# A change to a kernel

A Trainium2 kernel in Tile for eight cores. Each change is traced through the code before it is run; then its result is given, and at the end why.

## The inputs

From the reference program:

~~~python
kernel_name = 'mk_adaln_d1_jaxref_r8_904135'
~~~

The reference program's inputs, by name, type and shape, before any split over the cores:

~~~text
L0_attn_x: bfloat16 [4, 1024, 128]
L0_attn_W1: bfloat16 [128, 256]
L0_attn_b1: bfloat16 [256]
L0_attn_W2: bfloat16 [128, 256]
L0_attn_b2: bfloat16 [256]
L0_attn_conv_w: bfloat16 [256, 4]
L0_attn_conv_b: bfloat16 [256]
L0_attn_A_log: bfloat16 [256, 16]
L0_attn_x_proj_w: bfloat16 [256, 96]
L0_attn_dt_proj_w: bfloat16 [64, 256]
L0_attn_dt_proj_b: bfloat16 [256]
L0_attn_D_skip: bfloat16 [256]
L0_attn_Wo: bfloat16 [256, 128]
L0_attn_bo: bfloat16 [128]
L0_ffn_router_w: bfloat16 [8, 128]
L0_ffn_gate_w: bfloat16 [8, 352, 128]
L0_ffn_up_w: bfloat16 [8, 352, 128]
L0_ffn_down_w: bfloat16 [8, 128, 352]
L0_c: bfloat16 [4, 128]
L0_wmod: bfloat16 [128, 768]
~~~

## The kernel

This version passes the check below.

~~~python
import ml_dtypes
import numpy as np
from concourse import bass, mybir
from concourse.libnrt import PhysicalAddress, get_dma_mask_from_physical, logical_to_physical_core_id
BF = mybir.dt.bfloat16
F32 = mybir.dt.float32
F16 = mybir.dt.float16
OP = mybir.AluOpType
AF = mybir.ActivationFunctionType
GROUP = [list(range(8))]
DIRECT = 1
def input_shard_spec():
    batch = ("core_a", "core_b")
    every = ("core_a", "core_b", "hbm")
    return {
        "L0_attn_x": (batch, None, None),
        "L0_c": (batch, None),
        "L0_attn_W2": (None, "hbm"),
        "L0_attn_b2": ("hbm",),
        "L0_attn_A_log": ("hbm", None),
        "L0_attn_dt_proj_b": ("hbm",),
        "L0_attn_D_skip": ("hbm",),
        "L0_attn_dt_proj_w": (None, "hbm"),
        "L0_ffn_gate_w": (every, None, None),
        "L0_ffn_up_w": (every, None, None),
        "L0_ffn_down_w": (every, None, None),
    }
def some_engines(mask, n, skip=0):
    e = [i for i in range(16) if mask >> i & 1]
    return sum(1 << i for i in e[skip:skip + n])
def kernel(tc, ins, outs):
    nc = tc.nc
    V, S, G, P = nc.vector, nc.scalar, nc.gpsimd, nc.tensor
    inp = {k.replace("L0_attn_", "").replace("L0_ffn_", "").replace("L0_", ""): v for k, v in ins.items()}
    out = outs[0]
    bf = ml_dtypes.bfloat16
    eye = np.eye(128, dtype=np.float32)
    zst = np.zeros((128, 56), np.float32)
    zst[np.arange(128), 24 + np.arange(128) // 16] = 1
    k_eye = nc.inline_tensor(eye.astype(bf), "k_eye")
    k_small = nc.inline_tensor(np.concatenate([np.full((128, 128), 0.125), zst], 1).astype(bf), "k_small")
    with (
        tc.sbuf_pool(name="one", bufs=1) as one,
        tc.sbuf_pool(name="rot", bufs=4) as rot,
        tc.sbuf_pool(name="two", bufs=2) as two,
        tc.sbuf_pool(name="deep", bufs=6) as deep,
        tc.psum_pool(name="pm", bufs=3) as pm,
        tc.psum_pool(name="pb", bufs=1) as pb,
        tc.psum_pool(name="py", bufs=1) as py,
    ):
        def sb(shape, name, dt=BF):
            return one.tile(shape, dt, name=name)
        def ps2():
            return pm.tile([128, 2, 512], F32, name="mm")
        def ps():
            return ps2()[:, 0]
        warm = sb([128, 512], "warm")
        V.memset(warm[:], 0.0)
        pwarm = py.tile([128, 512], F32, name="y")
        def keep_warm(n):
            for _ in range(n):
                P.matmul(pwarm[:], lhsT=warm[:, 0:128], rhs=warm[:], start=True, stop=True)
        recv = [sb([128, 2, 256], f"recv{c}") for c in range(2)]
        gat = [sb([128, 2, 4, 2, 128], f"gat{c}") for c in range(2)]
        wmine = sb([128, 1088], "wmine")
        wall = sb([128, 8, 1088], "wall")
        for c in range(2):
            V.memset(gat[c][:].rearrange("p a b h f -> p (a b h f)").bitcast(F32), 0.0)
        V.memset(wmine[:, 960:1088], 0.0)
        with tc.collective(replica_groups=GROUP, shared_outs=[recv[0][:], recv[1][:], gat[0][:], gat[1][:], wall[:]], sems=5) as cc, \
                tc.manual_schedule(engines={mybir.EngineType.Activation, mybir.EngineType.PE, mybir.EngineType.DVE}):
            sems = cc.sems
            S.preload_act_table_set("natural_log_exp_and_others")
            xt = sb([128, 8, 128], "xt")
            x = inp["x"][0]
            for c in range(2):
                nc.sync.dma_start(xt[:, 4 * c:4 * c + 4], x[512 * c:512 * c + 512].rearrange("(p j) f -> p j f", j=4))
                if c == 0:
                    wmod = sb([128, 768], "wmod")
                    nc.sync.dma_start(wmod[:, 0:256], inp["wmod"][:, 0:256])
            ccol = sb([128, 1], "ccol")
            S.dma_start(ccol[:], inp["c"].rearrange("o d -> d o"))
            ident = sb([128, 128], "ident")
            S.dma_start(ident[:], k_eye[:])
            cwr = sb([1, 1024], "cwr")
            S.dma_start(cwr[:], inp["conv_w"].rearrange("d k -> (d k)").unsqueeze(0))
            W1 = sb([128, 2, 128], "W1")
            G.dma_start(W1[:], inp["W1"].rearrange("p (h d) -> p h d", h=2))
            alog = sb([128, 16], "alog")
            G.dma_start(alog[:], inp["A_log"][:, :])
            colb = sb([128, 8], "colb")
            cwd = sb([128, 2, 4], "cwd")
            nc.sync.dma_start(cwd[:], inp["conv_w"].rearrange("(h p) k -> p h k", h=2))
            nc.sync.dma_start(colb[:, 0:2], inp["b1"].rearrange("(h p) -> p h", h=2))
            nc.sync.dma_start(colb[:, 2:4], inp["conv_b"].rearrange("(h p) -> p h", h=2))
            wx = sb([128, 2, 96], "wx")
            nc.sync.dma_start(wx[:], inp["x_proj_w"].rearrange("(h p) c -> p h c", h=2))
            dtw = sb([64, 128], "dtw")
            nc.sync.dma_start(dtw[:], inp["dt_proj_w"][:, :])
            nc.sync.dma_start(colb[:, 5:6], inp["dt_proj_b"][:].unsqueeze(1))
            ksm = sb([128, 184], "ksm")
            nc.sync.dma_start(ksm[:], k_small[:])
            one8, zsel = ksm[:, 0:128], ksm[:, 128:184]
            W2 = sb([128, 128], "W2")
            nc.sync.dma_start(W2[:], inp["W2"][:, :])
            nc.sync.dma_start(colb[:, 4:5], inp["b2"][:].unsqueeze(1))
            nc.sync.dma_start(colb[:, 6:7], inp["D_skip"][:].unsqueeze(1))
            nc.sync.dma_start(wmod[:, 256:768], inp["wmod"][:, 256:768])
            gw = sb([88, 4, 128], "gw")
            uw = sb([88, 4, 128], "uw")
            dw = sb([128, 352], "dw")
            nc.sync.dma_start(gw[:], inp["gate_w"][0].rearrange("(t p) h -> p t h", p=88))
            nc.sync.dma_start(uw[:], inp["up_w"][0].rearrange("(t p) h -> p t h", p=88))
            nc.sync.dma_start(dw[:], inp["down_w"][0])
            rw = sb([8, 128], "rw")
            nc.sync.dma_start(rw[:], inp["router_w"][:, :])
            Wo = sb([128, 2, 128], "Wo")
            nc.sync.dma_start(Wo[:], inp["Wo"].rearrange("(h p) f -> p h f", p=128))
            bob = sb([128, 128], "bob")
            nc.sync.dma_start(bob[:], inp["bo"][:].unsqueeze(0).broadcast_to([128, 128]))
            own = (nc.sync.partition_id() & 1) * 128
            xres = sb([128, 4, 128], "xres")
            nc.sync.dma_start(xres[:], x.rearrange("(a p two) f -> p a (two f)", two=2, p=128)[:, :, bass.ds(own, 128)])
            half_v = nc.vector.partition_id() & 1
            half_p = nc.tensor.partition_id() & 1
            cst = sb([128, 4], "cst", F32)
            V.memset(cst[:, 0:1], 1e-5)
            V.memset(cst[:, 1:2], 1e-19)
            V.memset(cst[:, 2:3], 1.0)
            mhalf = sb([128, 4], "mhalf", F32)
            V.memset(mhalf[:], -0.5)
            eps5, eps19, onec = cst[:, 0:1], cst[:, 1:2], cst[:, 2:3]
            onesr = sb([1, 128], "onesr")
            V.memset(onesr[:], 1.0)
            hTe = sb([128, 514], "hTe")
            hTo = sb([128, 514], "hTo")
            for t in (hTe, hTo):
                V.memset(t[:, 0:2], 0.0)
            hb = sb([128, 8, 2, 514], "hb")
            G.memset(hb[:, :, :, 0:1], 0.0)
            L1 = sb([128, 2048], "L1")
            LA = sb([128, 2048], "LA")
            A = sb([128, 16], "A")
            Ae = sb([128, 16], "Ae", F32)
            L1v, LAv = L1[:].rearrange("p (a n) -> p a n", n=16), LA[:].rearrange("p (a n) -> p a n", n=16)
            for z in range(2):
                G.tensor_copy(L1v[:, z * 64:z * 64 + 64], ident[:, z * 64:z * 64 + 64].unsqueeze(2).broadcast_to([128, 64, 16]))
            sc = sb([128, 4], "sc", F32)
            schl = sb([128, 2], "schl")
            mods = sb([128, 8], "mods", F32)
            sa, ca1, sbm, cb1, gac, gbc = (mods[:, i:i + 1] for i in range(6))
            def silu_c():
                V.tensor_scalar(sc[:, 1:2], sc[:, 0:1], scalar1=1.0, scalar2=None, op0=OP.add)
                yield
                V.reciprocal(sc[:, 2:3], sc[:, 1:2])
                yield
                V.tensor_mul(sc[:, 3:4], sc[:, 2:3], ccol[:])
                yield
                V.tensor_copy(schl[:, 0:1], sc[:, 3:4])
                yield
                V.tensor_sub(schl[:, 1:2], sc[:, 3:4], schl[:, 0:1])
            def modcol(cols_):
                pmod = ps()
                for q, j in enumerate(cols_):
                    for z in range(2):
                        P.matmul(pmod[:, q:q + 1], lhsT=wmod[:, j * 128:(j + 1) * 128], rhs=schl[:, z:z + 1], start=(q == 0 and z == 0), stop=(z == 1), skip_group_check=True)
                return pmod
            st1 = sb([128, 8, 6], "st1", F32)
            mv1 = sb([128, 8, 2], "mv1", F32)
            rs1 = sb([128, 8], "rs1", F32)
            xh = sb([128, 8, 128], "xh")
            def stats(c, fill=()):
                fill = iter(fill)
                for j in range(c * 4, c * 4 + 4):
                    V.bn_stats(st1[:, j], xt[:, j])
                    next(fill, None)
                for j in range(c * 4, c * 4 + 4):
                    V.bn_aggr(mv1[:, j], st1[:, j])
                    next(fill, None)
                sl = slice(c * 4, c * 4 + 4)
                if c == 0:
                    S.activation(rs1[:, sl], mv1[:, sl, 1], AF.Ln, bias=eps5)
                    S.activation(rs1[:, sl], rs1[:, sl], AF.Exp, scale=-0.5)
                else:
                    G.tensor_scalar(rs1[:, sl], mv1[:, sl, 1], scalar1=1e-5, scalar2=None, op0=OP.add)
                    G.tensor_tensor(rs1[:, sl], rs1[:, sl], mhalf[:], op=OP.pow)
            def norm(c):
                for j in range(c * 4, c * 4 + 4):
                    V.tensor_scalar(xh[:, j], xt[:, j], scalar1=mv1[:, j, 0:1], scalar2=rs1[:, j:j + 1], op0=OP.subtract, op1=OP.mult)
            def streams(c):
                pt = ps()
                ptb = pt.bitcast(BF)
                for j in range(4):
                    P.transpose(ptb[:, j * 128:(j + 1) * 128], xh[:, c * 4 + j], ident[:])
                pv = ptb[:, 0:512].rearrange("d (a b p) -> d b a p", a=2, b=2)
                for par, dst in enumerate((hTe, hTo)):
                    dv = dst[:, 2 + 256 * c:258 + 256 * c].rearrange("d (p a) -> d a p", a=2)
                    if par == 0 or c == 1:
                        V.tensor_scalar(dv, pv[:, par], scalar1=ca1, scalar2=sa, op0=OP.mult, op1=OP.add)
                    else:
                        S.activation(dv, pv[:, par], AF.Identity, bias=sa, scale=ca1)
            W1k = sb([128, 2, 4, 128], "W1k")
            def w1k_rows():
                pc = ps2()
                for h in range(2):
                    P.matmul(pc[:, h], lhsT=onesr[:], rhs=cwr[:, h * 512:(h + 1) * 512], start=True, stop=True)
                return pc[:, 0], pc[:, 1]
            def w1k(h, pc):
                V.tensor_mul(W1k[:, h], pc.rearrange("p (d k) -> p k d", k=4), W1[:, h].unsqueeze(1).broadcast_to([128, 4, 128]))
            cols = sb([128, 8], "cols", F32)
            bc = sb([128, 2, 4], "bc", F32)
            fix = sb([128, 2, 3], "fix", F32)
            fixb = sb([128, 2, 4], "fixb")
            ub = sb([128, 2], "ub", F32)
            def bias_cols():
                V.tensor_mul(bc[:], cwd[:], colb[:, 0:2].unsqueeze(2).broadcast_to([128, 2, 4]))
                V.tensor_scalar(fix[:, :, 1], bc[:, :, 0], scalar1=-1.0, scalar2=None, op0=OP.mult)
                V.tensor_sub(fix[:, :, 2], fix[:, :, 1], bc[:, :, 1])
                V.tensor_add(ub[:], colb[:, 2:4], bc[:, :, 3])
                V.tensor_sub(fix[:, :, 0], fix[:, :, 2], bc[:, :, 2])
                V.tensor_sub(ub[:], ub[:], fix[:, :, 0])
                V.tensor_copy(fixb[:, :, 0:3], fix[:])
            b2c, dtb, Dc = cols[:, 4:5], cols[:, 5:6], cols[:, 6:7]
            diagD = sb([128, 128], "diagD")
            def late_cols():
                G.tensor_copy(cols[:, 4:7], colb[:, 4:7])
                G.tensor_scalar(diagD[:], ident[:], scalar1=Dc, scalar2=None, op0=OP.mult)
            def la_piece(z):
                (V if z == 0 else G).tensor_mul(LAv[:, z * 32:z * 32 + 32], L1v[:, z * 32:z * 32 + 32], A[:].unsqueeze(1).broadcast_to([128, 32, 16]))
            wxt = sb([64, 2, 128], "wxt")
            weff = sb([128, 2, 128], "weff")
            wbc = sb([128, 2, 2, 8, 16], "wbc")
            def fold_a():
                pt = ps()
                ptb = pt.bitcast(BF)
                for h in range(2):
                    P.transpose(ptb[0:64, h * 128:(h + 1) * 128], wx[:, h, 0:64], ident[:])
                V.tensor_copy(wxt[:], ptb[0:64, 0:256].rearrange("p (h f) -> p h f", h=2))
            def fold_b():
                pt = ps()
                for h in range(2):
                    P.matmul(pt[:, h * 128:(h + 1) * 128], lhsT=wxt[:, h], rhs=dtw[:], start=(h == 0), stop=True, skip_group_check=True)
                V.tensor_copy(weff[:], pt[:, 0:256].rearrange("p (h f) -> p h f", h=2))
            for h in range(2):
                G.tensor_copy(wbc[:, h], wx[:, h, 64:96].rearrange("p (b n) -> p b n", b=2).unsqueeze(2).broadcast_to([128, 2, 8, 16]))
            U = [sb([128, 2, 512], f"U{c}") for c in range(2)]
            gt = [sb([128, 512], f"gt{c}") for c in range(2)]
            D = [sb([128, 512], f"D{c}") for c in range(2)]
            ds_ = [sb([128, 256], f"ds{c}") for c in range(2)]
            du_ = [sb([128, 512], f"du{c}") for c in range(2)]
            lnd = [sb([128, 256], f"lnd{c}", F16) for c in range(2)]
            dup = [sb([128, 8, 2, 256], f"dup{c}") for c in range(2)]
            BC = [sb([128, 2, 2, 256], f"BC{c}") for c in range(2)]
            ve = [sb([128, 256], f"ve{c}") for c in range(2)]
            yg = [sb([128, 2, 256], f"yg{c}") for c in range(2)]
            taps = (((hTo, 2), (hTe, 1), (hTo, 1), (hTe, 0)), ((hTe, 1), (hTo, 1), (hTe, 0), (hTo, 0)))
            def conv(c, h):
                pu = ps()
                for par in range(2):
                    for k, (src, sh) in enumerate(taps[par]):
                        o = 2 + 256 * c - sh
                        P.matmul(pu[:, par * 256:par * 256 + 256], lhsT=W1k[:, h, k], rhs=src[:, o:o + 256], start=(par == 0 and k == 0), stop=(c == 1 and k == 3), skip_group_check=True)
                if c == 0:
                    P.matmul(pu[:, 0:2], lhsT=ident[:], rhs=fixb[:, h, 0:2], start=False, stop=True, skip_group_check=True)
                    P.matmul(pu[:, 256:257], lhsT=ident[:], rhs=fixb[:, h, 2:3], start=False, stop=True, skip_group_check=True)
                S.activation(U[c][:, h], pu, AF.Sigmoid, bias=ub[:, h:h + 1])
            def gates(c):
                pu = ps()
                for par, src in enumerate((hTe, hTo)):
                    P.matmul(pu[:, par * 256:par * 256 + 256], lhsT=W2[:], rhs=src[:, 2 + 256 * c:258 + 256 * c], start=(par == 0), stop=True, skip_group_check=True)
                S.activation(gt[c][:], pu, AF.Sigmoid, bias=b2c)
            def project(lhs, c, pz):
                for h in range(2):
                    P.matmul(pz, lhsT=lhs(h), rhs=U[c][:, h], start=(h == 0), stop=(h == 1))
            def front(c):
                pz = ps()
                project(lambda h: weff[:, h], c, pz)
                pbc = ps2()
                project(lambda h: wbc[:, h, 0], c, pbc[:, 0])
                project(lambda h: wbc[:, h, 1], c, pbc[:, 1])
                if c == 0:
                    keep_warm(9)
                m = two.tile([128, 512], F32, name="sm")
                V.tensor_scalar(m[:], pz, scalar1=dtb, scalar2=40.0, op0=OP.add, op1=OP.min)
                S.activation(m[:], m[:], AF.Exp)
                S.activation(m[:], m[:], AF.Ln, bias=onec)
                (V.tensor_copy if c == 0 else S.copy)(BC[c][:].rearrange("p a b t -> p b a t"), pbc[:].rearrange("p b (a t) -> p b a t", a=2))
                yield
                V.scalar_tensor_tensor(D[c][:], in0=pz, scalar=dtb, in1=m[:], op0=OP.add, op1=OP.max)
                V.tensor_add(ds_[c][:], D[c][:, 0:256], D[c][:, 256:512])
                V.tensor_mul(du_[c][:], D[c][:], U[c][:, bass.ds(half_v, 1), :].squeeze(1))
                for q in range(DIRECT if c == 0 else 0, 8):
                    for j in range(2):
                        i = q + 8 * j
                        nc.sync.dma_start(dup[c][:, q, j], du_[c][8 * i:8 * i + 8, 256:512].unsqueeze(1).broadcast_to([8, 16, 256]))
            def skip_terms(c):
                bcp = two.tile([128, 256], BF, name="bcp")
                V.tensor_mul(bcp[:], BC[c][:, 0, 0], BC[c][:, 0, 1])
                pc = ps()
                P.matmul(pc[:, 0:256], lhsT=one8, rhs=bcp[:], start=True, stop=True)
                yield
                V.tensor_mul(ve[c][:], du_[c][:, 0:256], pc[:, 0:256])
            def unit_front(c, q):
                a2 = deep.tile([128, 2, 256], F32, name="a2")
                gae = deep.tile([128, 2, 2, 256], BF, name="gae")
                direct = c == 0 and q < DIRECT
                if q == 0:
                    S.activation(lnd[c][:], du_[c][:, 0:256], AF.Ln, bias=eps19)
                def select(pp, lo, terms):
                    for ti, (L, rhs) in enumerate(terms):
                        for j in range(2):
                            g0 = 64 * j
                            lt = slice((q + 8 * j) * 128, (q + 8 * j + 1) * 128)
                            P.matmul(pp[:, j, lo:lo + 256], lhsT=L[g0:g0 + 64, lt], rhs=rhs[g0:g0 + 64], start=(lo == 0 and ti == 0), stop=(ti == len(terms) - 1), skip_group_check=True)
                py_, px = ps2(), ps2()
                if direct:
                    select(px, 0, ((L1, du_[c][:, 256:512]),))
                    S.copy(dup[c][:, q], px[:, :, 0:256])
                    px = ps2()
                select(py_, 0, ((LA, D[c][:, 256:512]), (L1, lnd[c][:])))
                S.activation(gae[:, 0], py_[:, :, 0:256], AF.Exp)
                select(px, 0, ((LA, ds_[c][:]),))
                select(px, 256, ((LA, D[c][:, 0:256]),))
                S.activation(a2[:], px[:, :, 0:256], AF.Exp)
                S.activation(gae[:, 1], px[:, :, 256:512], AF.Exp)
                return a2, gae
            def bcast(ap):
                return ap.unsqueeze(1).broadcast_to([128, 2, 256])
            def unit_mul(c, q, a2, gae):
                bb = rot.tile([128, 2, 256], BF, name="bb")
                ge = rot.tile([128, 2, 2, 256], BF, name="ge")
                (G if q % 2 else V).tensor_mul(bb[:], dup[c][:, q], bcast(BC[c][:, 1, 0]))
                V.tensor_mul(ge[:], gae[:], BC[c][:, 0].unsqueeze(2).broadcast_to([128, 2, 2, 256]))
                return bb, ge
            def unit_b(bb, ge):
                b2 = pb.tile([128, 512], F32, name="b2")
                for z in range(2):
                    P.matmul(b2[:], lhsT=ident[:], rhs=(ge[:, 0] if z else bb[:]).rearrange("p j t -> p (j t)"), start=(z == 0), stop=(z == 1))
                return b2
            def unit_scan(c, q, a2, ge, b2):
                hc = rot.tile([128, 2, 2, 256], BF, name="hc")
                for j in range(2):
                    init = 0.0 if c == 0 else hb[:, q, j, 256:257]
                    V.tensor_tensor_scan(hb[:, q, j, 256 * c + 1:256 * c + 257], a2[:, j], b2[:, j * 256:(j + 1) * 256], init, OP.mult, OP.add)
                G.tensor_mul(hc[:, 1], hb[:, q, :, 256 * c + 1:256 * c + 257], bcast(BC[c][:, 1, 1]))
                V.tensor_mul(hc[:, 0], hb[:, q, :, 256 * c:256 * c + 256], ge[:, 1])
                return hc
            def unit_y(c, q, hc, ypsum):
                for j in range(2):
                    o = 32 * (q // 4) + 64 * j
                    z0 = 24 - 8 * (q % 4)
                    P.matmul(ypsum[o:o + 32, :], lhsT=zsel[:, z0:z0 + 32], rhs=hc[:, :, j], start=(q % 4 == 0), stop=False, skip_group_check=True)
            def finish_y(c, ypsum):
                P.matmul(ypsum[:], lhsT=diagD[:], rhs=U[c][:, bass.ds(half_p, 1), :].squeeze(1), start=False, stop=False, skip_group_check=True)
                P.matmul(ypsum[:, 0:256], lhsT=ident[:], rhs=ve[c][:], start=False, stop=True, skip_group_check=True)
                V.tensor_mul(yg[c][:].rearrange("p a t -> p (a t)"), ypsum[:], gt[c][:])
            def exchange(c):
                for arm in tc.SwitchCoreId([mybir.EngineType.Pool], n=128):
                    ph = arm.pa.phys
                    rank = arm.logical % 8
                    base = arm.logical - rank
                    tr = []
                    for j in (0, 1):
                        d = logical_to_physical_core_id(base + (rank & ~1) + j, 0, trn_type="TRN2")
                        pa = PhysicalAddress.from_phys(d)
                        m = get_dma_mask_from_physical(ph, d)
                        tr.append(bass.RemoteDMATransfer(dma_engine_mask=some_engines(m, 8, 8 * j), srcs=[yg[c][:, j]], dsts=[bass.Dst(recv[c][:, rank & 1, :], rid=pa.rid, pnc=pa.pnc, write_sem=sems[c].sem)], alu_op=bass.HOSTGEN_ALU_COPY))
                    cc.remote_dma_fused(tr)
                cc.wait_inc(sems[c], 16, acquire=[recv[c][:]])
            gab = sb([128, 2, 128], "gab", F32)
            gWo = sb([128, 2, 128], "gWo")
            xr2 = sb([128, 4, 128], "xr2", F32)
            gbo = sb([128, 128], "gbo", F32)
            onesq = sb([128, 128], "onesq", F32)
            dg = sb([128, 2, 128], "dg", F32)
            idf = sb([128, 128], "idf", F32)
            def clamp():
                G.tensor_copy(idf[:], ident[:])
                G.memset(onesq[:], 1.0)
                pmod = modcol((3, 4, 2, 5))
                yield
                V.tensor_copy(mods[:, 2:3], pmod[:, 0:1])
                V.tensor_scalar(mods[:, 3:4], pmod[:, 1:2], scalar1=1.0, scalar2=None, op0=OP.add)
                raw = sb([128, 2], "graw", F32)
                sg = sb([128, 2], "gsgn", F32)
                V.tensor_copy(raw[:], pmod[:, 2:4])
                V.tensor_scalar(sg[:], raw[:], scalar1=0.0, scalar2=2.0, op0=OP.is_ge, op1=OP.mult)
                V.scalar_tensor_tensor(raw[:], in0=raw[:], scalar=-1.0, in1=raw[:], op0=OP.mult, op1=OP.max)
                V.tensor_scalar(raw[:], raw[:], scalar1=0.25, scalar2=None, op0=OP.max)
                V.scalar_tensor_tensor(mods[:, 4:6], in0=sg[:], scalar=-1.0, in1=raw[:], op0=OP.add, op1=OP.mult)
                for z in range(2):
                    G.tensor_scalar(dg[:, z], idf[:], scalar1=mods[:, 4 + z:5 + z], scalar2=None, op0=OP.mult)
                yield
                pg = ps()
                P.matmul(pg[:, 0:256], lhsT=onesq[:], rhs=dg[:].rearrange("p a f -> p (a f)"), start=True, stop=True)
                S.copy(gab[:].rearrange("p a f -> p (a f)"), pg[:, 0:256])
                G.tensor_mul(gWo[:], Wo[:], gab[:, 0].unsqueeze(1).broadcast_to([128, 2, 128]))
                G.tensor_mul(gbo[:], bob[:], gab[:, 0])
                G.tensor_add(xr2[:], xres[:], gbo[:].unsqueeze(1).broadcast_to([128, 4, 128]))
            rwT = sb([128, 8], "rwT", F32)
            def expert_weights():
                pt = ps()
                ptb = pt.bitcast(BF)
                for a, w in enumerate((gw, uw)):
                    for t in range(4):
                        P.transpose(ptb[:, a * 352 + t * 88:a * 352 + t * 88 + 88], w[:, t], ident[0:88, 0:88])
                S.copy(wmine[:, 0:704], ptb[:, 0:704])
                pt = ps()
                ptb = pt.bitcast(BF)
                for t, n in enumerate((128, 128, 96)):
                    P.transpose(ptb[0:n, t * 128:(t + 1) * 128], dw[:, t * 128:t * 128 + n], ident[:])
                P.transpose(ptb[:, 384:392], rw[:], ident[0:8, 0:8])
                S.copy(wmine[:, 704:960], ptb[:, 0:256])
                S.copy(wmine[0:96, 960:1088], ptb[0:96, 256:384])
                S.copy(rwT[:], ptb[:, 384:392])
                inc = cc.remote_dma_broadcast_einops(wall[:], wmine[:], remote_sem=sems[4], repeat="R p f -> S p R f")
                cc.wait_inc(sems[4], inc, acquire=[wall[:]])
            x2 = [sb([128, 2, 128], f"x2{c}", F32) for c in range(2)]
            h2T = [sb([128, 256], f"h2T{c}") for c in range(2)]
            xw = [sb([128, 8, 256], f"xw{c}") for c in range(2)]
            def router(c):
                po = ps()
                for tt in range(2):
                    for h in range(2):
                        P.matmul(po[:, tt * 128:(tt + 1) * 128], lhsT=recv[c][:, h, tt * 128:(tt + 1) * 128], rhs=gWo[:, h], start=(tt == 0 and h == 0), stop=(h == 1), skip_group_check=True)
                yield
                V.tensor_add(x2[c][:], po[:, 0:256].rearrange("p (a f) -> p a f", a=2), xr2[:, 2 * c:2 * c + 2])
                st = rot.tile([128, 2, 6], F32, name="st2")
                mv = rot.tile([128, 2, 2], F32, name="mv2")
                rs = rot.tile([128, 2], F32, name="rs2")
                for tt in range(2):
                    V.bn_stats(st[:, tt], x2[c][:, tt])
                    V.bn_aggr(mv[:, tt], st[:, tt])
                G.tensor_scalar(rs[:], mv[:, :, 1], scalar1=1e-5, scalar2=None, op0=OP.add)
                G.tensor_tensor(rs[:], rs[:], mhalf[:, 0:2], op=OP.pow)
                yield
                xn = two.tile([128, 2, 128], F32, name="xn")
                for tt in range(2):
                    V.tensor_scalar(xn[:, tt], x2[c][:, tt], scalar1=mv[:, tt, 0:1], scalar2=rs[:, tt:tt + 1], op0=OP.subtract, op1=OP.mult)
                yield
                pt = ps()
                for tt in range(2):
                    P.transpose(pt[:, tt * 128:(tt + 1) * 128], xn[:, tt], idf[:])
                yield
                h2f = two.tile([128, 256], F32, name="h2f")
                V.tensor_scalar(h2f[:], pt[:, 0:256], scalar1=cb1, scalar2=sbm, op0=OP.mult, op1=OP.add)
                V.tensor_copy(h2T[c][:], h2f[:])
                yield
                pl = ps()
                for tt in range(2):
                    P.matmul(pl[:, tt * 8:(tt + 1) * 8], lhsT=h2f[:, tt * 128:(tt + 1) * 128], rhs=rwT[:], start=(tt == 0), stop=True, skip_group_check=True)
                yield
                l = rot.tile([128, 2, 8], F32, name="lg")
                mx = rot.tile([128, 2, 8], F32, name="mx")
                e = rot.tile([128, 2, 8], F32, name="e")
                sm = rot.tile([128, 2, 1], F32, name="smx")
                wk = rot.tile([128, 2, 8], BF, name="wk")
                V.tensor_copy(l[:], pl[:, 0:16].rearrange("p (a f) -> p a f", a=2))
                for tt in range(2):
                    V.max(mx[:, tt], l[:, tt])
                V.tensor_sub(e[:], l[:], mx[:, :, 0:1].broadcast_to([128, 2, 8]))
                yield
                if c == 0:
                    S.activation(e[:], e[:], AF.Exp)
                else:
                    th = rot.tile([128, 2, 8], F32, name="th")
                    S.activation(th[:], e[:], AF.Tanh, scale=0.5)
                    V.tensor_scalar(e[:], th[:], scalar1=-1.0, scalar2=1.0, op0=OP.mult, op1=OP.add)
                    V.reciprocal(e[:], e[:])
                    V.scalar_tensor_tensor(e[:], in0=th[:], scalar=1.0, in1=e[:], op0=OP.add, op1=OP.mult)
                yield
                V.reduce_sum(sm[:], e[:], axis=mybir.AxisListType.X)
                V.reciprocal(sm[:], sm[:])
                for tt in range(2):
                    V.scalar_tensor_tensor(e[:, tt], in0=l[:, tt], scalar=mx[:, tt, 1:2], in1=e[:, tt], op0=OP.is_ge, op1=OP.mult)
                    V.tensor_scalar(wk[:, tt], e[:, tt], scalar1=sm[:, tt], scalar2=None, op0=OP.mult)
                yield
                for ep in range(4):
                    pw = ps()
                    for z in range(2):
                        for tt in range(2):
                            P.matmul(pw[:, z * 256 + tt * 128:z * 256 + (tt + 1) * 128], lhsT=wk[:, tt, 2 * ep + z:2 * ep + z + 1].broadcast_to([128, 128]), rhs=ident[:], start=(z == 0 and tt == 0), stop=True, skip_group_check=True)
                    ws = two.tile([128, 2, 256], BF, name="ws")
                    S.copy(ws[:].rearrange("p a f -> p (a f)"), pw)
                    V.tensor_mul(xw[c][:, 2 * ep:2 * ep + 2], ws[:], h2T[c][:].unsqueeze(1).broadcast_to([128, 2, 256]))
            def moe(c):
                acc = py.tile([128, 512], F32, name="y")
                units = [((e, 0), (e, 1)) for e in range(8)]
                units = [u for e in range(0, 8, 2) for u in (units[e], units[e + 1], ((e, 2), (e + 1, 2)))]
                def down(u, n, hm, first):
                    for j, (e, t) in enumerate(u):
                        for tt in range(2):
                            P.matmul(acc[:, tt * 128:(tt + 1) * 128], lhsT=hm[0:n, j * 256 + tt * 128:j * 256 + (tt + 1) * 128], rhs=wall[0:n, e, 704 + t * 128:832 + t * 128], start=(first and j == 0 and tt == 0), stop=False, skip_group_check=True)
                queue = []
                for ui, u in enumerate(units):
                    yield
                    n = 96 if u[0][1] == 2 else 128
                    gu = ps2()
                    gp, up = gu[:, 0], gu[:, 1]
                    for base, pp, rhs in ((0, gp, lambda e: h2T[c][:]), (352, up, lambda e: xw[c][:, e])):
                        for j, (e, t) in enumerate(u):
                            P.matmul(pp[0:n, j * 256:(j + 1) * 256], lhsT=wall[:, e, base + t * 128:base + t * 128 + n], rhs=rhs(e), start=(j == 0), stop=True, skip_group_check=True)
                    sg = rot.tile([128, 512], BF, name="sg")
                    S.activation(sg[0:n], gp[0:n], AF.Silu)
                    hm = rot.tile([128, 512], BF, name="hm")
                    if ui % 3 == 2:
                        us = two.tile([128, 512], BF, name="us")
                        S.copy(us[0:n], up[0:n])
                        V.tensor_mul(hm[0:n], sg[0:n], us[0:n])
                    else:
                        V.tensor_mul(hm[0:n], sg[0:n], up[0:n])
                    queue.append((u, n, hm, ui == 0))
                    if len(queue) > 2:
                        down(*queue.pop(0))
                for a in queue:
                    down(*a)
                fin = two.tile([128, 2, 128], BF, name="fin")
                f32 = two.tile([128, 2, 128], F32, name="fin32")
                V.tensor_mul(f32[:], acc[:, 0:256].rearrange("p (a f) -> p a f", a=2), gab[:, 1].unsqueeze(1).broadcast_to([128, 2, 128]))
                V.tensor_add(fin[:], f32[:], x2[c][:])
                for arm in tc.SwitchCoreId([mybir.EngineType.Pool], n=512):
                    ph = arm.pa.phys
                    rank = arm.logical % 8
                    base = arm.logical - rank
                    d = logical_to_physical_core_id(base, arm.node_id_4, trn_type="TRN2")
                    pa = PhysicalAddress.from_phys(d)
                    m = get_dma_mask_from_physical(ph, d)
                    cc.remote_dma_fused([
                        bass.RemoteDMATransfer(dma_engine_mask=some_engines(m, 4, 4 * tt), srcs=[fin[:, tt]], dsts=[bass.Dst(gat[c][:, tt, rank // 2, rank % 2, :], rid=pa.rid, pnc=pa.pnc, write_sem=sems[2 + c].sem)], alu_op=bass.HOSTGEN_ALU_COPY)
                        for tt in range(2)
                    ])
                    if rank == 0:
                        cc.wait_inc(sems[2 + c], 64, acquire=[gat[c][:]])
                o = out.rearrange("b (c a p h) f -> c p a b (h f)", c=2, a=2, p=128, h=2)[c]
                for tt in range(2):
                    nc.sync.dma_start(out=o[:, tt], in_=gat[c][:, tt].rearrange("p b h f -> p b (h f)"))
            S.activation(sc[:, 0:1], ccol[:], AF.Exp, scale=-1.0)
            keep_warm(6)
            stats(0, silu_c())
            S.activation(Ae[:], alog[:], AF.Exp)
            S.preload_act_table_set("sigmoid_and_others")
            G.tensor_scalar(A[:], Ae[:], scalar1=-1.0, scalar2=-3e38, op0=OP.mult, op1=OP.max)
            pmod = modcol((0, 1))
            rows = w1k_rows()
            keep_warm(3)
            norm(0)
            V.tensor_copy(mods[:, 0:1], pmod[:, 0:1])
            V.tensor_scalar(mods[:, 1:2], pmod[:, 1:2], scalar1=1.0, scalar2=None, op0=OP.add)
            w1k(0, rows[0])
            streams(0)
            w1k(1, rows[1])
            bias_cols()
            late_cols()
            fold_a()
            keep_warm(2)
            stats(1)
            conv(0, 0)
            fold_b()
            for z in range(4):
                la_piece(z)
            conv(0, 1)
            S.preload_act_table_set("natural_log_exp_and_others")
            cl = clamp()
            next(cl)
            next(cl)
            f0 = front(0)
            next(f0)
            list(f0)
            norm(1)
            units = [(c, q) for c in range(2) for q in range(8)]
            fr, md = {}, {}
            yp = [py.tile([128, 512], F32, name="y")]
            r0 = router(0)
            def conv_b():
                conv(1, 0)
                conv(1, 1)
            plan = {0: [0], 1: [1], 2: [2, 3], 3: [4], 4: [5, 6], 5: [7]}
            for i in range(8, 16):
                plan.setdefault(i if i < 10 else i - 1 if i < 13 else i - 2, []).append(i)
            f1, k0, k1 = front(1), skip_terms(0), skip_terms(1)
            extra = {
                2: [lambda: streams(1), lambda: next(k0)],
                3: [lambda: list(k0), lambda: list(cl)],
                5: [lambda: S.preload_act_table_set("sigmoid_and_others"), conv_b],
                6: [lambda: gates(0), lambda: gates(1), lambda: S.preload_act_table_set("natural_log_exp_and_others")],
                7: [lambda: next(f1)],
                9: [lambda: next(k1)],
                10: [expert_weights, lambda: list(k1)],
                13: [lambda: (next(r0), next(r0))],
                14: [lambda: (next(r0), next(r0))],
                15: [lambda: (next(r0), next(r0))],
                16: [lambda: (next(r0), next(r0))],
                17: [lambda: list(r0)],
            }
            bbs, b2s, hcs = {}, {}, {}
            for st in range(16 + 3):
                if 0 <= st - 2 < 16:
                    b2s[st - 2] = unit_b(*bbs[st - 2])
                if 0 <= st - 3 < 16:
                    c, q = units[st - 3]
                    unit_y(c, q, hcs[st - 3], yp[c])
                if st == 8:
                    list(f1)
                for i in plan.get(st, ()):
                    fr[i] = unit_front(*units[i])
                if st == 2:
                    hcs[0] = unit_scan(*units[0], fr[0][0], bbs[0][1], b2s[0])
                if 0 <= st - 1 < 16:
                    bbs[st - 1] = unit_mul(*units[st - 1], *fr[st - 1])
                if 0 < st - 2 < 16:
                    i = st - 2
                    hcs[i] = unit_scan(*units[i], fr[i][0], bbs[i][1], b2s[i])
                if st - 3 in (7, 15):
                    finish_y(c, yp[c])
                    exchange(c)
                    if c == 0:
                        yp.append(py.tile([128, 512], F32, name="y"))
                for fn in extra.get(st, ()):
                    fn()
            S.preload_act_table_set("silu_and_others")
            m0, r1, m1 = moe(0), router(1), moe(1)
            done = False
            n = 0
            for _ in m0:
                n += 1
                if n > 5:
                    next(r1, None)
            list(r1)
            list(m1)
~~~

## The check

Each version is built for the chip and then run in the instruction-level simulator with its race detector on. The run must end, and the outputs must be finite and agree with the reference within bounds. A version can fail by a data race, a semaphore race, a deadlock, NaN or inf, wrong values, a read of memory that it has not written, or a refusal by the build. The simulator fills memory that was never written with NaN and refuses most reads of bytes that still belong to an earlier tile. Tile gives a tile its slot at its first write; tiles of one tag take their slots in the order in which the code first writes them, while other ready work may be reordered; a deadlock over slots is found when the kernel is built.

## Change 1, to the kernel above

~~~diff
--- before.py
+++ after.py
@@ -57,9 +57,10 @@
         warm = sb([128, 512], "warm")
         V.memset(warm[:], 0.0)
         pwarm = py.tile([128, 512], F32, name="y")
-        def keep_warm(n):
+        def keep_warm(n, late=False):
+            dst = ps() if late else pwarm[:]
             for _ in range(n):
-                P.matmul(pwarm[:], lhsT=warm[:, 0:128], rhs=warm[:], start=True, stop=True)
+                P.matmul(dst, lhsT=warm[:, 0:128], rhs=warm[:], start=True, stop=True)
         recv = [sb([128, 2, 256], f"recv{c}") for c in range(2)]
         gat = [sb([128, 2, 4, 2, 128], f"gat{c}") for c in range(2)]
         wmine = sb([128, 1088], "wmine")
@@ -419,7 +420,8 @@
             h2T = [sb([128, 256], f"h2T{c}") for c in range(2)]
             xw = [sb([128, 8, 256], f"xw{c}") for c in range(2)]
             def router(c):
-                po = ps()
+                rps = ps if c == 0 else lambda: pb.tile([128, 512], F32, name="b2")
+                po = rps()
                 for tt in range(2):
                     for h in range(2):
                         P.matmul(po[:, tt * 128:(tt + 1) * 128], lhsT=recv[c][:, h, tt * 128:(tt + 1) * 128], rhs=gWo[:, h], start=(tt == 0 and h == 0), stop=(h == 1), skip_group_check=True)
@@ -438,7 +440,7 @@
                 for tt in range(2):
                     V.tensor_scalar(xn[:, tt], x2[c][:, tt], scalar1=mv[:, tt, 0:1], scalar2=rs[:, tt:tt + 1], op0=OP.subtract, op1=OP.mult)
                 yield
-                pt = ps()
+                pt = rps()
                 for tt in range(2):
                     P.transpose(pt[:, tt * 128:(tt + 1) * 128], xn[:, tt], idf[:])
                 yield
@@ -446,7 +448,7 @@
                 V.tensor_scalar(h2f[:], pt[:, 0:256], scalar1=cb1, scalar2=sbm, op0=OP.mult, op1=OP.add)
                 V.tensor_copy(h2T[c][:], h2f[:])
                 yield
-                pl = ps()
+                pl = rps()
                 for tt in range(2):
                     P.matmul(pl[:, tt * 8:(tt + 1) * 8], lhsT=h2f[:, tt * 128:(tt + 1) * 128], rhs=rwT[:], start=(tt == 0), stop=True, skip_group_check=True)
                 yield
@@ -476,44 +478,50 @@
                     V.tensor_scalar(wk[:, tt], e[:, tt], scalar1=sm[:, tt], scalar2=None, op0=OP.mult)
                 yield
                 for ep in range(4):
+                    if ep:
+                        yield
                     pw = ps()
                     for z in range(2):
                         for tt in range(2):
                             P.matmul(pw[:, z * 256 + tt * 128:z * 256 + (tt + 1) * 128], lhsT=wk[:, tt, 2 * ep + z:2 * ep + z + 1].broadcast_to([128, 128]), rhs=ident[:], start=(z == 0 and tt == 0), stop=True, skip_group_check=True)
-                    ws = two.tile([128, 2, 256], BF, name="ws")
+                    ws = rot.tile([128, 2, 256], BF, name="bb")
                     S.copy(ws[:].rearrange("p a f -> p (a f)"), pw)
                     V.tensor_mul(xw[c][:, 2 * ep:2 * ep + 2], ws[:], h2T[c][:].unsqueeze(1).broadcast_to([128, 2, 256]))
-            def moe(c):
-                acc = py.tile([128, 512], F32, name="y")
-                units = [((e, 0), (e, 1)) for e in range(8)]
-                units = [u for e in range(0, 8, 2) for u in (units[e], units[e + 1], ((e, 2), (e + 1, 2)))]
-                def down(u, n, hm, first):
-                    for j, (e, t) in enumerate(u):
-                        for tt in range(2):
-                            P.matmul(acc[:, tt * 128:(tt + 1) * 128], lhsT=hm[0:n, j * 256 + tt * 128:j * 256 + (tt + 1) * 128], rhs=wall[0:n, e, 704 + t * 128:832 + t * 128], start=(first and j == 0 and tt == 0), stop=False, skip_group_check=True)
-                queue = []
-                for ui, u in enumerate(units):
-                    yield
-                    n = 96 if u[0][1] == 2 else 128
-                    gu = ps2()
-                    gp, up = gu[:, 0], gu[:, 1]
-                    for base, pp, rhs in ((0, gp, lambda e: h2T[c][:]), (352, up, lambda e: xw[c][:, e])):
-                        for j, (e, t) in enumerate(u):
-                            P.matmul(pp[0:n, j * 256:(j + 1) * 256], lhsT=wall[:, e, base + t * 128:base + t * 128 + n], rhs=rhs(e), start=(j == 0), stop=True, skip_group_check=True)
-                    sg = rot.tile([128, 512], BF, name="sg")
-                    S.activation(sg[0:n], gp[0:n], AF.Silu)
-                    hm = rot.tile([128, 512], BF, name="hm")
-                    if ui % 3 == 2:
-                        us = two.tile([128, 512], BF, name="us")
-                        S.copy(us[0:n], up[0:n])
-                        V.tensor_mul(hm[0:n], sg[0:n], us[0:n])
-                    else:
-                        V.tensor_mul(hm[0:n], sg[0:n], up[0:n])
-                    queue.append((u, n, hm, ui == 0))
-                    if len(queue) > 2:
-                        down(*queue.pop(0))
-                for a in queue:
-                    down(*a)
+            quads = [[(e, 0), (e, 1), (e + 1, 0), (e + 1, 1)] for e in range(0, 8, 2)]
+            groups = [quads[0], quads[1], [(e, 2) for e in range(4)], quads[2], quads[3], [(e, 2) for e in range(4, 8)]]
+            sgs, hms, accs = {}, {}, {}
+            def half_matmuls(tile, k, base, rhs):
+                n = 96 if k % 3 == 2 else 128
+                for j, (e, t) in enumerate(groups[k]):
+                    P.matmul(tile[0:n, j // 2, (j % 2) * 256:(j % 2) * 256 + 256], lhsT=wall[:, e, base + t * 128:base + t * 128 + n], rhs=rhs(e), start=(j % 2 == 0), stop=True, skip_group_check=True)
+                return n
+            def moe_g(c, k):
+                gp = ps2()
+                n = half_matmuls(gp, k, 0, lambda e: h2T[c][:])
+                sg = deep.tile([128, 2, 512], BF, name="gae")
+                S.activation(sg[0:n], gp[0:n], AF.Silu)
+                sgs[c, k] = sg
+            def moe_u(c, k, via=False):
+                up = ps2()
+                n = half_matmuls(up, k, 352, lambda e: xw[c][:, e])
+                hm = rot.tile([128, 2, 512], BF, name="ge")
+                if via:
+                    us = rot.tile([128, 2, 512], BF, name="hc")
+                    S.copy(us[0:n], up[0:n])
+                    up = us
+                V.tensor_mul(hm[0:n], sgs[c, k][0:n], up[0:n])
+                hms[c, k] = hm
+            def moe_down(c, k):
+                if k == 0:
+                    accs[c] = py.tile([128, 512], F32, name="y")
+                acc, hm = accs[c], hms[c, k]
+                n = 96 if k % 3 == 2 else 128
+                for j, (e, t) in enumerate(groups[k]):
+                    for tt in range(2):
+                        o = (j % 2) * 256 + tt * 128
+                        P.matmul(acc[:, tt * 128:(tt + 1) * 128], lhsT=hm[0:n, j // 2, o:o + 128], rhs=wall[0:n, e, 704 + t * 128:832 + t * 128], start=(k == 0 and j == 0 and tt == 0), stop=False, skip_group_check=True)
+            def moe_out(c):
+                acc = accs[c]
                 fin = two.tile([128, 2, 128], BF, name="fin")
                 f32 = two.tile([128, 2, 128], F32, name="fin32")
                 V.tensor_mul(f32[:], acc[:, 0:256].rearrange("p (a f) -> p a f", a=2), gab[:, 1].unsqueeze(1).broadcast_to([128, 2, 128]))
@@ -586,11 +594,19 @@
                 7: [lambda: next(f1)],
                 9: [lambda: next(k1)],
                 10: [expert_weights, lambda: list(k1)],
-                13: [lambda: (next(r0), next(r0))],
-                14: [lambda: (next(r0), next(r0))],
-                15: [lambda: (next(r0), next(r0))],
-                16: [lambda: (next(r0), next(r0))],
-                17: [lambda: list(r0)],
+                12: [lambda: next(r0)],
+                13: [lambda: next(r0)],
+                14: [lambda: next(r0)],
+                15: [lambda: next(r0)],
+                16: [lambda: next(r0)],
+            }
+            mids = {
+                12: [lambda: next(r0)],
+                14: [lambda: next(r0)],
+                15: [lambda: next(r0)],
+                16: [lambda: next(r0), lambda: S.preload_act_table_set("silu_and_others"), lambda: moe_g(0, 0), lambda: keep_warm(2, True)],
+                17: [lambda: moe_g(0, 1), lambda: next(r0), lambda: next(r0)],
+                18: [lambda: moe_g(0, 2), lambda: next(r0), lambda: next(r0, None)],
             }
             bbs, b2s, hcs = {}, {}, {}
             for st in range(16 + 3):
@@ -603,6 +619,8 @@
                     list(f1)
                 for i in plan.get(st, ()):
                     fr[i] = unit_front(*units[i])
+                for fn in mids.get(st, ()):
+                    fn()
                 if st == 2:
                     hcs[0] = unit_scan(*units[0], fr[0][0], bbs[0][1], b2s[0])
                 if 0 <= st - 1 < 16:
@@ -617,13 +635,41 @@
                         yp.append(py.tile([128, 512], F32, name="y"))
                 for fn in extra.get(st, ()):
                     fn()
-            S.preload_act_table_set("silu_and_others")
-            m0, r1, m1 = moe(0), router(1), moe(1)
-            done = False
-            n = 0
-            for _ in m0:
-                n += 1
-                if n > 5:
-                    next(r1, None)
+            r1 = router(1)
+            moe_g(0, 3)
+            moe_u(0, 0)
+            moe_g(0, 4)
+            moe_u(0, 1)
+            moe_down(0, 0)
+            moe_g(0, 5)
+            moe_u(0, 2)
+            moe_down(0, 1)
+            moe_u(0, 3)
+            moe_down(0, 2)
+            next(r1)
+            next(r1)
+            moe_u(0, 4)
+            next(r1)
+            next(r1)
+            moe_down(0, 3)
+            next(r1)
+            next(r1)
+            moe_u(0, 5)
+            moe_g(1, 0)
+            moe_down(0, 4)
+            next(r1)
+            moe_g(1, 1)
+            moe_down(0, 5)
+            next(r1)
+            moe_out(0)
+            next(r1)
+            moe_g(1, 2)
             list(r1)
-            list(m1)
+            for k in range(6):
+                moe_u(1, k, via=k % 2 == 1)
+                if k + 3 < 6:
+                    moe_g(1, k + 3)
+                if k > 0:
+                    moe_down(1, k - 1)
+            moe_down(1, 5)
+            moe_out(1)
~~~

### Trace

1. Hunks in diff order.
 - `keep_warm(n, late=False)`: the target becomes a fresh `ps()` tile (tag `mm`) when late, else `pwarm`.
 - `router`: for c=1, `po`, `pt` and `pl` come from pool `pb`, tag `b2`, one bank.
 - `router` tail: a yield before ep 1, 2 and 3; `ws` moves from `two` to `rot` tag `bb`.
 - `moe` is split into `moe_g`, `moe_u`, `moe_down`, `moe_out`: four (e,t) pairs per group, two-bank `mm` tiles, SBUF tags `gae` (6 slots), `ge` (4), `hc` (4), and `y` for the accumulator.
 - `extra` and the new `mids`: new places for `next(r0)`, the silu preload, `moe_g(0,0..2)` and `keep_warm(2, True)`.
 - Tail: an explicit order replaces the generator loop.

2. Late `keep_warm`. `ps` is defined before `keep_warm` is called. At st 16, `yp[1]` occupies the only `y` slot, so `pwarm` would be unusable; the late form writes an `mm` tile instead. Nobody reads it, but both matmuls have `start=True`, and the next owner of the slot is written by PE, whose matmuls complete in program order. The early calls, the last being `keep_warm(9)` in `front(0)`, come before `yp[0]` is first written at st 3.

3. Does r0 receive the right number of nexts? Its yields: 1 after `po`, 2 after `rs`, 3 after `xn`, 4 after `pt`, 5 after `h2T`, 6 after `pl`, 7 after the subtraction, 8 after exp, 9 after `wk`, then 10, 11, 12 after ep 0, 1, 2. A thirteenth call finishes ep 3.
 Calls: st 12 mids 1, extra 2; st 13 extra 3; st 14 mids 4, extra 5; st 15 mids 6, extra 7; st 16 mids 8, extra 9; st 17 mids 10, 11; st 18 mids 12, 13. The thirteenth is `next(r0, None)`, so no StopIteration escapes, and all of `xw[0]` is written in the loop.

4. Are r0's inputs there? `exchange(0)` runs at st 10 (st-3 = 7) and acquires `recv[0]`; call 1 is at st 12. `gWo` and `xr2` come from `list(cl)` at st 3. `rwT` and `wall` come from `expert_weights` at st 10. `moe_g(0,0)` at st 16 reads `h2T[0]`, written by call 5 at st 14. All writers stand earlier.

5. Activation tables. The last `unit_front` is unit 15 at st 13 (i-2), so its Exp precedes the preload at st 16. r0's Exp is call 8, the first entry of st 16's mids, before `S.preload_act_table_set("silu_and_others")`. Afterwards ACT runs Silu, copies and r1's Tanh, and Tanh already followed this preload in the old order.

6. `mm` tag, three slots. Can PE wait for a slot whose reader stands later in the code? `po` is written by call 1 and read by call 2 in the same st, with only `unit_mul` and `unit_scan` between, which take no `mm`. The same holds for `pt` (calls 4, 5) and `pl` (6, 7). `moe_g` and `moe_u` have their tile read by ACT or DVE in the next statement. `pw` is read by `S.copy` at once. No `mm` tile is held across three later ones in the changed code.

7. `b2` tag, one slot. The last `unit_b` is unit 15 at st 17 and its scan is also at st 17. r1's `po` follows the loop. `po` is read in call 2, `pt` is written in call 4 and read in call 5, `pl` is written in call 6 and read in call 7. Each is read before the next is first written. Shapes match: 512 fp32, one bank. The tiles are indexed directly as `po[:, ...]`, which works for a tile as for an AP.

8. `y` tag, one slot. `yp[1]` is last read in `finish_y` at st 18; `accs[0]` is allocated and first written in `moe_down(0,0)` after that. `moe_out(0)` reads it before `moe_down(1,0)` allocates `accs[1]`. No cycle.

9. `gae` tag: [128,2,512] bf16 is 2048 bytes, as is [128,2,2,256]. Unit 15's `gae` is read only by `unit_mul` at st 16, which comes after `moe_g(0,0)` of that st. Would that block? `sg(0,0)` is the 17th tile and takes the place of unit 10, consumed at st 11; later ones replace 11, 12, then 13, 14, 15 after the loop, all consumed. `sg(1,0)` replaces `sg(0,0)`, read by `moe_u(0,0)` earlier. In the final loop at k=0, `moe_g(1,3)` replaces `sg(0,3)`, already read.

10. `ge` tag, four slots, 2048 bytes. `hm(0,0..3)` replace units 12..15, whose last reads are at st 17. `hm(0,4)` needs `hm(0,0)`, read by `moe_down(0,0)` before `moe_u(0,4)`. `hm(0,5)` needs down(0,1) and `hm(1,0)` needs down(0,2): both earlier. For c=1, `moe_u(1,4)` needs down(1,0), issued at k=1.

11. `bb` tag, four slots. ws0 and ws1 at st 17 replace bb 12 and 13; ws2 and ws3 at st 18 replace 14 and 15. bb 15 is read by `unit_b` at the top of st 17. `hc`: `us` for k=1,3,5 comes after `unit_y` of unit 15 at st 18; size 2048 bytes again.

12. PSUM bits in `half_matmuls`. k=0: (0,0) writes bank 0 columns 0-255 with start, (0,1) columns 256-511 without, (1,0) bank 1 with start, (1,1) without. The Trainium skill page on PSUM says `first_mm` clears the whole bank over the quadrants written, and a later matmul overwrites where bits are clear. j=1 and j=3 therefore overwrite. At k=2, n=96 covers three quadrants for both matmuls, and only `[0:n]` is read. Each matmul output stays within one bank.

13. Coverage. Groups are e0-1, e2-3, t=2 of e0-3, e4-5, e6-7, t=2 of e4-7: 24 pairs, each once. `n = 96` for k 2 and 5 fits columns 256..351 of each 352-wide block. `moe_down` reads `hm[.., j // 2, (j % 2)*256 + tt*128]`, matching the producer. Weights for t=2 are columns 960..1087. Its one start, at k=0, spans 128 partitions, so tt=1 overwrites on cleared bits and all else accumulates.

14. Operands. `V.tensor_mul(hm, sg, up)` has one PSUM input; with `via`, both are SBUF starting at partition 0. Silu reads a two-bank tile, as `S.activation(gae[:, 1], px[:, :, 256:512], ...)` already does. SBUF shrinks: the `sg`, `hm`, `us` and `ws` tags vanish.

15. r1 order. Six calls precede `moe_g(1,0)`, and `h2T[1]` is written in call 5. Calls 7, 8, 9 follow; then `list(r1)` fills `xw[1]` before `moe_u(1,0)`. Call 1 follows `exchange(1)` at st 18. r1's `G` work is in call 2, before `moe_out(0)`, where rank 0 waits for 64; no peer's send of `fin` depends on that wait. `moe_out` has no yield and both calls run it.

16. Weighing. No fault found. The riskiest new access is `sg(0,0)` taking a `gae` slot while unit 15's is still live, closed by `bufs=6` and unit 10 being read at st 11. Next is the unstarted half-bank write, closed by `start=(j % 2 == 0)`. The forecast is a pass.

Verdict before the run: it passes the check (chance of passing: 88 in 100).

### Result

The version passed the check.

## Why change 1 passed

A near version deadlocked:

~~~text
concourse.bass_interp.DeadlockException: Deadlock detected!
Tile y_432 (needed by I-528, InstMatmult from kernel.py::352) is waiting for a slot of tag 'y' (without tag= or offset=, a tile's tag is its name) of pool 'py' (bufs=1); all of that tag's slots are held by y_117.
If the tiles on a line above must be live at the same time, raise bufs= for their tag or give some of them another tag.
Core 0, ins I-529, InstMatmult from kernel.py::352 deadlocked waiting for instruction I-528, InstMatmult from kernel.py::352 to start in instruction I-529
[cut]
~~~

From that version to this one:

~~~diff
--- before.py
+++ after.py
@@ -58,7 +58,8 @@
         V.memset(warm[:], 0.0)
         pwarm = py.tile([128, 512], F32, name="y")
-        def keep_warm(n):
+        def keep_warm(n, late=False):
+            dst = ps() if late else pwarm[:]
             for _ in range(n):
-                P.matmul(pwarm[:], lhsT=warm[:, 0:128], rhs=warm[:], start=True, stop=True)
+                P.matmul(dst, lhsT=warm[:, 0:128], rhs=warm[:], start=True, stop=True)
         recv = [sb([128, 2, 256], f"recv{c}") for c in range(2)]
         gat = [sb([128, 2, 4, 2, 128], f"gat{c}") for c in range(2)]
@@ -604,5 +605,5 @@
                 14: [lambda: next(r0)],
                 15: [lambda: next(r0)],
-                16: [lambda: next(r0), lambda: S.preload_act_table_set("silu_and_others"), lambda: moe_g(0, 0), lambda: keep_warm(2)],
+                16: [lambda: next(r0), lambda: S.preload_act_table_set("silu_and_others"), lambda: moe_g(0, 0), lambda: keep_warm(2, True)],
                 17: [lambda: moe_g(0, 1), lambda: next(r0), lambda: next(r0)],
                 18: [lambda: moe_g(0, 2), lambda: next(r0), lambda: next(r0, None)],
~~~

The place most easily broken is the single `y` slot: `tc.psum_pool(name="py", bufs=1)`. Three owners precede the tail: `pwarm`, `yp[0]` (first written by `unit_y` at st 3) and `yp[1]`. A tile keeps its slot until its last accessor, and the PE is under `tc.manual_schedule`, so its matmuls keep code order.

The near version called `keep_warm(2)` at st 16, so `pwarm`'s last write came long after `yp[0]`'s first. Its message reads "Tile y_432 ... is waiting for a slot of tag 'y'", held by `y_117`. Likely `y_432` is `yp[0]` and `y_117` is `pwarm`; the message prints no variable names. `yp[0]` waits for `pwarm` to end, and `pwarm` cannot end until PE passes `yp[0]`'s matmul.

Here `dst = ps() if late else pwarm[:]` with `keep_warm(2, True)` sends the st 16 matmuls to a fresh `mm` tile (`bufs=3`). `pwarm`'s last write is then `keep_warm(9)` in `front(0)`, before the loop. `accs[0]` is written after `finish_y` has read `yp[1]`, and `accs[1]` after `moe_out(0)`. The slot rule comes from the message and from Tile's release of a tile after its accessors.

On a chip. No chip run of this version is shown, and a pass in the simulator leaves that open.

The trace in hindsight. The forecast was right. Step 2 decided it, with step 8 for the later owners of `y`. Step 2 has the right cure, but the near run shows an earlier block than its "`yp[1]` occupies the only `y` slot": likely `yp[0]` at st 3 waits on `pwarm`.

Step 10 is false in "units 12..15, whose last reads are at st 17": units 12, 13, 14 and 15 are last read at st 14, 15, 16 and 17. Step 15 is false in "rank 0 waits for 64": `cc.wait_inc` there only declares the count, and later reads of `gat[c]` wait. Neither changes the result.

Step 16 ranked the `gae` slot above the `y` slot, where the near version failed. The pass settles the slot doubts in steps 6 to 11.

To carry over. When a late call reuses a tile from a `bufs=1` tag, check whether that tile's last access now falls after the first write of another tile of the tag on an engine whose order is fixed.
